# A change to a kernel

A Trainium2 kernel in raw Bass. Each change is traced through the code before it is run; then its result is given, and at the end why.

## The inputs

From the reference program:

~~~python
kernel_name = 'mk_adj_ffn_d1_adj_r2_03d0fb'
~~~

The reference program's inputs, by name, type and shape:

~~~text
x: float32 [4096, 256]
adj: int32 [4096, 4096]
L0_gnn_W_w: float32 [256, 256]
L0_gnn_W_b: float32 [256]
L0_gnn_a: float32 [64, 1]
L0_ffn_Wg: float32 [256, 8]
L0_ffn_bg: float32 [8]
L0_ffn_W1: float32 [8, 256, 1024]
L0_ffn_b1: float32 [8, 1024]
L0_ffn_W2: float32 [8, 1024, 256]
L0_ffn_b2: float32 [8, 256]
L0_ffn_Ws1: float32 [256, 1024]
L0_ffn_bs1: float32 [1024]
L0_ffn_Ws2: float32 [1024, 256]
L0_ffn_bs2: float32 [256]
~~~

## The kernel

This version passes the check below. Parts that the changes do not touch are left out, as marked.

~~~python
from contextlib import ExitStack
import math
import concourse.bass as bass
from concourse import mybir
F32 = mybir.dt.float32
F16 = mybir.dt.float16
F8 = mybir.dt.float8e4
I32 = mybir.dt.int32
U32 = mybir.dt.uint32
ALU = mybir.AluOpType
ACT = mybir.ActivationFunctionType
AX = mybir.AxisListType.X
RMAX = bass.bass_isa.ReduceOp.max
P = 128
N = 4096
D = 256
H = 8
HD = D // H
DC = D // P
NT = N // P
BI = 1024
NB = N // BI
IT = BI // P
VC = HD + 1
VW = 4 * VC
S0 = 2 * H
CW = S0 + D
NPAIR = NT // 2
MINUS_ONE = 0xB8
GJ = 4
NG = NT // GJ
ACT_T = [2, 2, 2, 3, 2, 2, 2, 3]
DVE_T = [GJ - n for n in ACT_T]
RING = 4
STAGE = 2
VSCALE = 256.0
STEP = 2.0 ** 40
BANK = 512
E = 8
K = 2
F = 1024
FC = F // P
EW = 8 * F
UNITS = 4 * (E + 1)
SLOT = 256
SUB = SLOT // P
SH_A = N // SLOT // 2
MOE_SLOTS = (K * N - E) // SLOT + E
SLOTS = 2 * SH_A + MOE_SLOTS
SH_B = SH_A + MOE_SLOTS
N_ROWS = SLOTS * SLOT
XS = 16.0
WS = 256.0
def rsqrt_refined(nc, done, y, t, v):
    done(nc.vector.reciprocal(y, y))
    done(nc.vector.tensor_tensor(t, y, y, ALU.mult))
    done(nc.vector.tensor_tensor(t, t, v, ALU.mult))
    done(nc.vector.tensor_scalar(t, t, -0.5, 1.5, ALU.mult, ALU.add))
    done(nc.vector.tensor_tensor(y, y, t, ALU.mult))
def gat(nc, ctx, hext, x, x_t, adj_t, w_t, w_n, b_w, a, w_all, s_dram, v_dram, d_dram, w16_dram, xs_dram):
    def sb(name, shape, dt=F32):
        return ctx.enter_context(nc.sbuf_tensor(name, shape, dt))
    def ps(name, shape):
        return ctx.enter_context(nc.psum_tensor(name, shape, F32))
    def sem(name):
        return ctx.enter_context(nc.semaphore(name))
    wext = sb("wext", [P, DC, CW])
    wn_sb = sb("wn_sb", [P, DC, D])
    acol = sb("acol", [P, 2])
# ... lines 70 to 72 left out
    bias = sb("bias", [P, CW])
# ... lines 74 to 77 left out
    rstd = sb("rstd", [P, NT])
# ... lines 79 to 83 left out
    dmxa = sb("dmxa", [P, H])
    dcol = sb("dcol", [P, H, 2, NT])
    fw = sb("fw", [P, 2, NT, H])
    ab = sb("ab", [P, 2, NT, H])
    lnc = sb("lnc", [P, 1])
# ... lines 89 to 96 left out
    VB = NT * 2 * VC * 4
    v32 = [flat[:, o:o + VB].bitcast(F32).rearrange("p (t s c) -> p t s c", s=2, c=VC) for o in (NT * BI, 0)]
    v_cur = sb("v_cur", [P, 2, NT, VW], F16)
    d_cur = sb("d_cur", [P, 2, 2, NT])
    s_cur = sb("s_cur", [P, 2, BI])
    comb = sb("comb", [P, 2, IT, 2, 2, VC])
    hp = hext[:, :, S0:CW]
    pw = sb("pw", [P, 2, IT, VC])
    den = sb("den", [P, NT, H])
    flag = sb("flag", [P, IT])
    fl = sb("fl", [P, IT, HD])
    HV = NT // 2 * 2 * VC
    wbuf = sb("wbuf", [P, 2 * HV])
    wf = wbuf[:, 0:F]
    w16 = wbuf[:, F:2 * F].bitcast(F16).rearrange("p (l c) -> p l c", l=2)
    zeros = sb("zeros", [P, 2 * D], F16)
    pv32 = wbuf[:, 0:HV].rearrange("p (t s c) -> p t s c", s=2, c=VC)
    pvb = wbuf[:, HV:2 * HV].bitcast(F16)
    pvb5 = pvb.rearrange("p (t s l c) -> p t s l c", s=2, l=2, c=VC)
    acc = [[ps(f"acc{q}{k}", [P, BANK]) for k in range(3)] for q in range(2)]
    aux = [ps(f"aux{k}", [P, BANK]) for k in range(2)]
    h_ps_buf = [acc[0][0], acc[0][1], acc[0][2], acc[1][0]]
    names = """w_in a_in ident_ok stats_ok var_ok std_ok h_ps h_ok sT_ps sT_ok wa_ps wa_ok dmx_ok dmxa_ok fw_in
        fw_ok v32_ok vhi_ok vb_ok vb_out pvch d_ok d_out hm_ps hm_ok dch pch ach conv_ok dve_t act_t m_ready pe_done
        comb_ok comb_free hp_ok hm_in settled z_ok z_out wf_in wch w16_out""".split()
    S = {n: sem(n) for n in names}
    x_in = [sem(f"x_in{k}") for k in range(4)]
    xt_in = [sem(f"xt_in{k}") for k in range(4)]
    x2_in = [sem(f"x2_in{k}") for k in range(2)]
    v_in = [sem(f"v_in{q}") for q in range(2)]
    st_out = [sem(f"st_out{k}") for k in range(2)]
    sc_in = [sem(f"sc_in{q}") for q in range(2)]
    adj_in = [sem(f"adj_in{k}") for k in range(STAGE)]
    XH = NT // 2
    x_again = [x_sb[:, k * XH:(k + 1) * XH, :] for k in range(2)]
    adj_v = adj_t.rearrange("b (n k) p i -> b n p k i", k=2)
    def acc_tile(q, it, a0, a1):
        o = (it % 3) * VW
        return acc[q][it // 3][:, o + a0:o + a1]
    def settle(eng):
        eng.sem_inc(S["settled"], 1)
    stage_f = [stage[:, k, :, :].bitcast(F32).rearrange("p a i -> p (a i)").rearrange("p (t d) -> p t d", d=D) for k in range(2)]
    V_ORDER = [2, 3, 4, 0, 5, 1, 6, 7]
    block = ctx.enter_context(nc.Block())
    @block.sync
    def _(sp):
        sp.dma_start(wn_sb[:, :, :], w_n.rearrange("(c p) n -> p c n", p=P)).then_inc(S["w_in"], 16)
        sp.dma_start(wext[:, :, S0:CW], w_t.rearrange("(c p) n -> p c n", p=P)).then_inc(S["w_in"], 16)
        for k in range(4):
            sp.dma_start(xt_sb[:, :, k * 1024:(k + 1) * 1024], x_t[:, :, k * 1024:(k + 1) * 1024].rearrange("c p n -> p c n")).then_inc(xt_in[k], 16)
            sp.dma_start(x_sb[:, k * 8:k * 8 + 8, :], x[k * 1024:(k + 1) * 1024, :].rearrange("(t p) d -> p t d", p=P)).then_inc(x_in[k], 16)
        def load_pair(b, n, k):
            sp.dma_start(stage[:, k, :, :], adj_v[bass.ds(b, 1), n].rearrange("a p k i -> (a p) k i")).then_inc(adj_in[k], 16)
        load_pair(0, 0, 0)
        load_pair(0, 1, 1)
        for n in range(2, NPAIR):
            sp.wait_ge(S["conv_ok"], n - 1)
            load_pair(0, n, n % 2)
            if n == 9:
                for k in range(2):
                    sp.wait_ge(st_out[k], 16 * (NT // 8))
                for q in range(2):
                    sp.dma_start(s_cur[:, q, :], s_dram[q:q + 1, 0:BI].broadcast_to([P, BI])).then_inc(sc_in[q], 16)
                sp.wait_ge(S["d_ok"], 1)
                sp.dma_start(d_dram.rearrange("h p c -> p h c"), dcol[:, :, :, :].rearrange("p h a t -> p h (a t)")).then_inc(S["d_out"], 16)
        sp.wait_ge(S["d_out"], 16)
        def step(b, h, masks_too, first_block=False):
            g = b * H + h
            if masks_too:
                for k in range(2):
                    sp.wait_ge(S["conv_ok"], g * 2 + NPAIR - 1 + k)
                    load_pair(b + 1, 2 * h + k, k)
            if b == NB - 1 and h >= H - 2 if isinstance(b, int) else False:
                return
            q, b2, h2 = h % 2, b + (h + 2) // H, (h + 2) % H
            if first_block:
                sp.wait_ge(S["vb_out"], 32 * (V_ORDER.index(h2) + 1))
            sp.wait_ge(S["pe_done"], g * NG + NG)
            sp.dma_start(v_cur[:, q, :, :].rearrange("p t c -> p (t c)"), v_dram[h2]).then_inc(v_in[q], 16)
            sp.dma_start(d_cur[:, q, :, :].rearrange("p a t -> p (a t)"), d_dram[h2]).then_inc(v_in[q], 16)
            sp.dma_start(s_cur[:, q, :], s_dram[h2:h2 + 1, bass.ds(b2 * BI, BI)].broadcast_to([P, BI])).then_inc(sc_in[q], 16)
        for h in range(H):
            step(0, h, True, True)
        with sp.Fori(1, NB - 1) as b:
            for h in range(H):
                step(b, h, True)
        for h in range(H):
            step(NB - 1, h, False)
            if h == 2:
                for k in range(2):
                    sp.dma_start(x_again[k], x[k * XH * P:(k + 1) * XH * P, :].rearrange("(t p) d -> p t d", p=P)).then_inc(x2_in[k], 16)
        sp.wait_ge(S["w16_out"], 16 * UNITS)
        sp.wait_ge(S["z_out"], 16)
    @block.gpsimd
    def _(pool):
        nc.gpsimd.memset(ident[:, :], 0.0).then_inc(S["pch"], 1)
        nc.gpsimd.memset(lnc[:, :], math.log(VSCALE)).then_inc(S["pch"], 1)
        nc.gpsimd.memset(ones[:, :], 1.0).then_inc(S["pch"], 1)
        pool.wait_ge(S["pch"], 3)
        nc.gpsimd.affine_select(out=ident[:, :], in_=ident[:, :], compare_op=ALU.not_equal, fill=1.0, base=0,
                                pattern=[[-1, P]], channel_multiplier=1).then_inc(S["ident_ok"], 1)
        nc.gpsimd.memset(zeros[:, :], 0.0).then_inc(S["z_ok"], 1)
        pool.wait_ge(S["dmx_ok"], 1)
        nc.gpsimd.partition_all_reduce(dmxa[:, :], dmx[:, :], P, RMAX).then_inc(S["dmxa_ok"], 1)
        nv = [0]
        def v_done(ins):
            nv[0] += 1
            ins.then_inc(S["pvch"], 1)
            pool.wait_ge(S["pvch"], nv[0])
        stored = [0]
        def build_v(h):
            for k in range(2):
                sl = slice(k * NT // 2, (k + 1) * NT // 2)
                if stored[0]:
                    pool.wait_ge(S["vb_out"], 16 * stored[0])
                for s in range(2):
                    f = fw[:, s, sl, h:h + 1]
                    nc.gpsimd.tensor_tensor(pv32[:, :, s, 0:HD], hp[:, sl, h * HD:(h + 1) * HD], f.broadcast_to([P, NT // 2, HD]), ALU.mult).then_inc(S["pvch"], 1)
                    nc.gpsimd.tensor_copy(pv32[:, :, s, HD:VC], f).then_inc(S["pvch"], 1)
                nv[0] += 4
                pool.wait_ge(S["pvch"], nv[0])
                v_done(nc.gpsimd.tensor_copy(pvb5[:, :, :, 0, :], pv32))
                v_done(nc.gpsimd.tensor_tensor(pvb5[:, :, :, 1, :], pv32, pvb5[:, :, :, 0, :], ALU.subtract))
                pool.dma_start(v_dram[h].rearrange("p (k c) -> k p c", k=2)[k], pvb).then_inc(S["vb_out"], 16)
                stored[0] += 1
        LINKS = 9
        def finish_head(b, h, q):
            g = b * H + h
            link = [0]
            def done(ins):
                link[0] += 1
                ins.then_inc(S["pch"], 1)
                pool.wait_ge(S["pch"], 3 + g * LINKS + link[0])
            pool.wait_ge(S["comb_ok"], g + 3)
            al = ab[:, 0, bass.ds(b * IT, IT), h:h + 1].broadcast_to([P, IT, VC])
            be = ab[:, 1, bass.ds(b * IT, IT), h:h + 1].broadcast_to([P, IT, VC])
            for s in range(2):
                done(nc.gpsimd.tensor_tensor(pw[:, s], comb[:, q, :, s, 0, :], comb[:, q, :, s, 1, :], ALU.add))
            done(nc.gpsimd.tensor_tensor(pw[:, 0], pw[:, 0], al, ALU.mult))
            done(nc.gpsimd.tensor_tensor(pw[:, 1], pw[:, 1], be, ALU.mult))
            done(nc.gpsimd.tensor_tensor(pw[:, 0], pw[:, 0], pw[:, 1], ALU.add))
            settle(pool)
            done(nc.gpsimd.tensor_scalar(flag[:, :], pw[:, 0, :, HD], 0.0, None, ALU.is_equal))
            done(nc.gpsimd.tensor_tensor(den[:, bass.ds(b * IT, IT), h], pw[:, 0, :, HD], flag[:, :], ALU.add))
            done(nc.gpsimd.tensor_tensor(fl[:, :, :], flag[:, :].rearrange("p (t o) -> p t o", o=1).broadcast_to([P, IT, HD]),
                                         hmean[:, h * HD:(h + 1) * HD].rearrange("p (o c) -> p o c", o=1).broadcast_to([P, IT, HD]), ALU.mult))
            done(nc.gpsimd.tensor_tensor(hp[:, bass.ds(b * IT, IT), h * HD:(h + 1) * HD], pw[:, 0, :, 0:HD], fl[:, :, :], ALU.add))
            pool.sem_inc(S["comb_free"], 1)
        def split_unit(u):
            if not isinstance(u, int) or u:
# ... lines 247 to 251 left out
            pool.wait_ge(S["wch"], u * 3 + 1)
            if not isinstance(u, int) or u:
                pool.wait_ge(S["w16_out"], u * 16)
            settle(pool)
            nc.gpsimd.tensor_copy(w16[:, 0, :], wf).then_inc(S["wch"], 1)
            pool.wait_ge(S["wch"], u * 3 + 2)
            nc.gpsimd.tensor_tensor(w16[:, 1, :], wf, w16[:, 0, :], ALU.subtract).then_inc(S["wch"], 1)
            pool.wait_ge(S["wch"], u * 3 + 3)
            pool.dma_start(w16_dram[bass.ds(u, 1)].rearrange("o p l c -> (o p) (l c)"), w16.rearrange("p l c -> p (l c)")).then_inc(S["w16_out"], 16)
        pool.wait_ge(S["fw_ok"], 4)
        pool.sem_inc(S["comb_free"], 1)
        build_v(V_ORDER[0])
        build_v(V_ORDER[1])
        pool.wait_ge(S["hm_ok"], 1)
        for h in range(H):
            for v in ([2, 3], [4, 5], [6], [7])[h] if h < 4 else []:
                build_v(V_ORDER[v])
            finish_head(0, h, h % 2)
            if h == 4:
                pool.wait_ge(S["z_ok"], 1)
                pool.dma_start(xs_dram[0:MOE_SLOTS * SLOT, :].rearrange("(p r) c -> p r c", p=P),
                               zeros[:, :].rearrange("p (o c) -> p o c", o=1).broadcast_to([P, MOE_SLOTS * SUB, 2 * D])).then_inc(S["z_out"], 16)
                pool.wait_ge(S["vb_out"], 16 * stored[0])
            for u in ([], [], [], [], [0, 1], [2, 3], [4, 5], [6, 7, 8])[h]:
                split_unit(u)
        with pool.Fori(1, NB) as b:
# ... lines 278 to 282 left out
    def _(pe):
# ... lines 284 to 287 left out
        for c in range(DC):
            for k in range(DC):
                nc.tensor.matmul(wa[:, c * S0:(c + 1) * S0], wn_sb[:, k, c * P:(c + 1) * P], ablk[:, k, :], start=(c == 0 and k == 0), stop=(k == DC - 1), skip_group_check=True)
        for k in range(DC):
            last = nc.tensor.matmul(wa[0:1, 2 * S0:3 * S0], bcol[:, k:k + 1], ablk[:, k, :], start=False, stop=(k == DC - 1), skip_group_check=True)
        last.then_inc(S["wa_ps"], 1)
        pe.wait_ge(S["wa_ok"], 2)
        nc.tensor.matmul(acc[0][0][:, 0:CW], ones[0:1, :], bext[:, :], start=True, stop=True)
        for c in range(DC):
            last = nc.tensor.matmul(acc[0][1][:, 0:CW], ones[:, :], wext[:, c, :], start=(c == 0), stop=(c == DC - 1))
        last.then_inc(S["wa_ps"], 1)
        pe.wait_ge(S["wa_ok"], 3)
        def transpose_scores(t):
            pe.wait_ge(S["h_ok"], t + 1)
            if t % 4 == 0 and t >= 8:
                pe.wait_ge(S["sT_ok"], t // 4 - 1)
            last = nc.tensor.transpose(aux[(t // 4) % 2][:, (t % 4) * P:(t % 4 + 1) * P], hext[:, t, 0:P], ident[:, :])
            if t % 4 == 3:
                last.then_inc(S["sT_ps"], 1)
        for t in range(NT):
            if t % 8 == 0:
                pe.wait_ge(xt_in[t // 8], 16)
            if t >= 4:
                pe.wait_ge(S["h_ok"], t - 3)
            for c in range(DC):
                last = nc.tensor.matmul(h_ps_buf[t % 4][:, 0:CW], xt_sb[:, c, t * P:(t + 1) * P], wext[:, c, :], start=(c == 0), stop=(c == DC - 1))
            last.then_inc(S["h_ps"], 1)
            if t >= 2:
                transpose_scores(t - 2)
        transpose_scores(NT - 2)
        transpose_scores(NT - 1)
        for t in range(NT):
            last = nc.tensor.matmul(acc[1][1][:, 0:D], ones[:, :], hp[:, t, :], start=(t == 0), stop=(t == NT - 1))
        last.then_inc(S["hm_ps"], 1)
        pe.wait_ge(S["hm_ok"], 1)
        def head(b, r, q, par):
            g = b * H + 2 * r + q
            pe.wait_ge(v_in[q], (b * (H // 2) + r) * 32 + 32)
            for n in range(NG):
                if n == 0:
                    pe.wait_ge(S["comb_ok"], g + 1)
                pe.wait_ge(S["m_ready"], g * NG + n + 1)
                settle(pe)
                for jj in range(GJ):
                    j = n * GJ + jj
                    slot = j % (RING * GJ)
                    for it in range(IT):
                        nc.tensor.matmul(acc_tile(q, it, 0, VW), m_ring[:, slot, it * P:(it + 1) * P], v_cur[:, q, j, :],
                                         start=(j == 0 and it % 3 == 0), stop=False, skip_group_check=True)
                        last = nc.tensor.matmul(acc_tile(q, it, 2 * VC, VW), mask[par][:, j, it * P:(it + 1) * P], v_cur[:, q, j, 2 * VC:VW],
                                                start=False, stop=(j == NT - 1), skip_group_check=True)
                last.then_inc(S["pe_done"], 1)
        with pe.Fori(0, NB, 2) as b:
            for par in range(2):
                with pe.Fori(0, H // 2) as r:
                    head(b + par, r, 0, par)
                    head(b + par, r, 1, par)
    @block.scalar
    def _(act):
        act.dma_start(bcol[:, :], b_w.rearrange("(c p) -> p c", p=P)).then_inc(S["w_in"], 16)
        act.dma_start(bext[:, S0:CW], b_w.rearrange("(a n) -> a n", a=1)).then_inc(S["w_in"], 16)
        for q in range(4):
            act.dma_start(acol[32 * q:32 * q + 32, :], a.rearrange("(s c) o -> c (s o)", s=2)).then_inc(S["a_in"], 16)
        def root(k):
            act.wait_ge(S["var_ok"], k + 1)
            nc.scalar.activation(rstd[:, k * 8:k * 8 + 8], var[:, k * 8:k * 8 + 8], ACT.Sqrt).then_inc(S["std_ok"], 1)
        for k in range(4):
            root(k)
        for k in range(NT // 4):
            act.wait_ge(S["sT_ps"], k + 1)
            if k >= 2:
                act.wait_ge(st_out[k % 2], 16 * (k // 2))
            nc.scalar.activation(st_sb[:, k % 2, :], aux[k % 2][0:H, :], ACT.Copy).then_inc(S["sT_ok"], 1)
            act.wait_ge(S["sT_ok"], k + 1)
            act.dma_start(s_dram[:, k * 4 * P:(k + 1) * 4 * P], st_sb[:, k % 2, :]).then_inc(st_out[k % 2], 16)
        act.wait_ge(S["fw_in"], 1)
        nc.scalar.activation(fw[:, 0], fw[:, 0], ACT.Exp, bias=lnc[:, :]).then_inc(S["fw_ok"], 1)
        nc.scalar.activation(fw[:, 1], fw[:, 1], ACT.Exp, bias=lnc[:, :]).then_inc(S["fw_ok"], 1)
        for h in range(2):
            act.wait_ge(S["v32_ok"], h + 1)
            v5 = v_cur[:, h, :, :].rearrange("p t (s l c) -> p t s l c", s=2, l=2)
            nc.scalar.activation(v5[:, :, :, 0, :], v32[h], ACT.Copy).then_inc(S["vhi_ok"], 1)
        act.wait_ge(S["fw_in"], 2)
        nc.scalar.activation(ab[:, :, :, :], ab[:, :, :, :], ACT.Exp).then_inc(S["fw_ok"], 1)
        act.wait_ge(S["hm_ps"], 1)
        nc.scalar.activation(hmean[:, :], acc[1][1][:, 0:D], ACT.Copy, scale=1.0 / N).then_inc(S["hm_ok"], 1)
        act.wait_ge(S["vb_ok"], 2)
        def head(g, r, q):
            act.wait_ge(v_in[q], r * 32 + 32)
            act.wait_ge(sc_in[q], r * 16 + 16)
            for n in range(NG):
                if isinstance(g, int) and g == 0:
                    if n >= RING:
                        act.wait_ge(S["pe_done"], n - RING + 1)
                else:
                    act.wait_ge(S["pe_done"], g * NG + n - RING + 1)
                settle(act)
                for jj in range(ACT_T[n]):
                    j = n * GJ + jj
                    nc.scalar.activation(m_ring[:, j % (RING * GJ), :], s_cur[:, q, :], ACT.Sigmoid,
                                         bias=d_cur[:, q, 1, j:j + 1], scale=STEP, saturate=False).then_inc(S["act_t"], 1)
        head(0, 0, 0)
        head(1, 0, 1)
        with act.Fori(1, NB * H // 2) as r:
            head(2 * r, r, 0)
            head(2 * r + 1, r, 1)
        for k in range(4):
            act.wait_ge(S["hm_in"], k + 1)
            nc.scalar.activation(stage_f[k % 2], stage_f[k % 2], ACT.Exp).then_inc(S["ach"], 1)
    @block.vector
    def _(dve):
        nd = [0]
        def done(ins):
            nd[0] += 1
            ins.then_inc(S["dch"], 1)
            dve.wait_ge(S["dch"], nd[0])
        dve.sem_inc(S["comb_ok"], 2)
        done(nc.vector.memset(ablk[:, :, :], 0.0))
        dve.wait_ge(S["a_in"], 64)
        for q in range(4):
            for c in range(DC):
                for s in range(2):
                    k = s * H + c * 4 + q
                    last = nc.vector.tensor_copy(ablk[32 * q:32 * q + 32, c, k:k + 1], acol[32 * q:32 * q + 32, s:s + 1])
        done(last)
        dve.sem_inc(S["wa_ok"], 1)
        def statistics(k):
            dve.wait_ge(x_in[k], 16)
            for t in range(k * 8, k * 8 + 8):
                nc.vector.bn_stats(stats[:, t, :], x_sb[:, t, :]).then_inc(S["stats_ok"], 1)
            dve.wait_ge(S["stats_ok"], k * 8 + 8)
            for t in range(k * 8, k * 8 + 8):
                last = nc.vector.bn_aggr(mv[:, t, :], stats[:, t, :])
            done(last)
            sl = slice(k * 8, k * 8 + 8)
            nc.vector.tensor_scalar(var[:, sl], mv[:, sl, 1], 1e-5, None, ALU.add).then_inc(S["var_ok"], 1)
        def refine(k):
            sl = slice(k * 8, k * 8 + 8)
            dve.wait_ge(S["std_ok"], k + 1)
            rsqrt_refined(nc, done, rstd[:, sl], tmp[:, sl], var[:, sl])
        dve.wait_ge(S["wa_ps"], 1)
        nc.vector.tensor_copy(wext[:, :, 0:S0], aux[0][:, 0:2 * S0].rearrange("p (c k) -> p c k", c=DC))
        nc.vector.tensor_copy(bext[:, 0:S0], aux[0][0:1, 2 * S0:3 * S0]).then_inc(S["wa_ok"], 1)
        for k in range(4):
            statistics(k)
        dve.wait_ge(S["wa_ps"], 2)
        nc.vector.tensor_copy(bias[:, :], acc[0][0][:, 0:CW])
        for c in range(DC):
            last = nc.vector.scalar_tensor_tensor(out=wext[:, c, :], in0=acc[0][1][:, 0:CW], scalar=-1.0 / D, in1=wext[:, c, :], op0=ALU.mult, op1=ALU.add)
        done(last)
        dve.sem_inc(S["wa_ok"], 1)
        refine(0)
        def convert(par, n, k, count):
            dve.wait_ge(adj_in[k], count)
            settle(dve)
            nc.vector.tensor_scalar(mask_u8[par][:, bass.ds(2 * n, 2), :], stage[:, k, :, :], 0, MINUS_ONE, ALU.not_equal, ALU.mult).then_inc(S["conv_ok"], 1)
        for k in range(4):
            for t in range(k * 8, k * 8 + 8):
                dve.wait_ge(S["h_ps"], t + 1)
                nc.vector.scalar_tensor_tensor(out=hext[:, t, :], in0=h_ps_buf[t % 4][:, 0:CW], scalar=rstd[:, t:t + 1], in1=bias[:, :], op0=ALU.mult, op1=ALU.add).then_inc(S["h_ok"], 1)
                if t >= 16 and t % 2:
                    n = (t - 16) // 2
                    convert(0, n, n % 2, n // 2 * 16 + 16)
            if k < 3:
                refine(k + 1)
        dve.wait_ge(S["h_ok"], NT)
        dst = hext[:, :, H:2 * H]
        nc.vector.tensor_reduce(dmx[:, :], dst.rearrange("p t h -> p h t"), AX, ALU.max).then_inc(S["dmx_ok"], 1)
        nc.vector.tensor_scalar(dcol[:, :, 0, :], dst.rearrange("p t h -> p h t"), -1.0, None, ALU.mult)
        nc.vector.tensor_scalar(dcol[:, :, 1, :], dst.rearrange("p t h -> p h t"), STEP, None, ALU.mult).then_inc(S["d_ok"], 1)
        dve.wait_ge(S["d_ok"], 1)
        nc.vector.tensor_copy(d_cur[:, :, :, :], dcol[:, 0:2, :, :])
        convert(0, 8, 0, 8 // 2 * 16 + 16)
        dve.wait_ge(S["dmxa_ok"], 1)
        dmb = dmxa[:, :].rearrange("p (o h) -> p o h", o=1).broadcast_to([P, NT, H])
        done(nc.vector.tensor_tensor(fw[:, 0], dst, dmb, ALU.subtract))
        done(nc.vector.tensor_scalar(fw[:, 1], fw[:, 0], 0.2, None, ALU.mult))
        dve.sem_inc(S["fw_in"], 1)
        done(nc.vector.tensor_tensor(ab[:, 0], hext[:, :, 0:H], dmb, ALU.add))
        done(nc.vector.tensor_scalar(ab[:, 1], ab[:, 0], -0.8, 0.0, ALU.mult, ALU.min))
        done(nc.vector.tensor_scalar(ab[:, 0], ab[:, 0], 0.8, 0.0, ALU.mult, ALU.min))
        dve.sem_inc(S["fw_in"], 1)
        dve.wait_ge(S["fw_ok"], 2)
        done(nc.vector.tensor_scalar(fw[:, 1], fw[:, 1], -1.0, None, ALU.mult))
        dve.sem_inc(S["fw_ok"], 1)
        def v_low(h):
            v5 = v_cur[:, h, :, :].rearrange("p t (s l c) -> p t s l c", s=2, l=2)
            dve.wait_ge(S["vhi_ok"], h + 1)
            nc.vector.tensor_tensor(v5[:, :, :, 1, :], v32[h], v5[:, :, :, 0, :], ALU.subtract).then_inc(S["vb_ok"], 1)
            dve.wait_ge(S["vb_ok"], h + 1)
            dve.sem_inc(v_in[h], 32)
        for h in range(2):
            for s in range(2):
                f = fw[:, s, :, h:h + 1]
                nc.vector.tensor_tensor(v32[h][:, :, s, 0:HD], hp[:, :, h * HD:(h + 1) * HD], f.broadcast_to([P, NT, HD]), ALU.mult)
                last = nc.vector.tensor_copy(v32[h][:, :, s, HD:VC], f)
            last.then_inc(S["v32_ok"], 1)
            for n in range(9 + 2 * h, 11 + 2 * h):
                convert(0, n, n % 2, n // 2 * 16 + 16)
            v_low(h)
        for n in range(13, NPAIR):
            convert(0, n, n % 2, n // 2 * 16 + 16)
        dve.wait_ge(S["conv_ok"], NPAIR)
        ms = m_ring.bitcast(U32)
        mk = [m.bitcast(U32) for m in mask]
        def evacuate(g, q):
            dve.wait_ge(S["pe_done"], g * NG + NG)
            if not (isinstance(g, int) and g == 0):
                dve.wait_ge(S["comb_free"], g)
            for k in range(3):
                t0, t1 = 3 * k, min(3 * k + 3, IT)
                last = nc.vector.tensor_copy(comb[:, q, t0:t1, :, :, :].rearrange("p t s l c -> p (t s l c)"), acc[q][k][:, 0:(t1 - t0) * VW])
            last.then_inc(S["comb_ok"], 1)
        def head(b, r, q, first=False):
            g = b * H + 2 * r + q
            par = b % 2
            dve.wait_ge(v_in[q], (b * (H // 2) + r) * 32 + 32)
            dve.wait_ge(sc_in[q], (b * (H // 2) + r) * 16 + 16)
            for n in range(NG):
                if first:
                    if n >= RING:
                        dve.wait_ge(S["pe_done"], n - RING + 1)
                else:
                    dve.wait_ge(S["pe_done"], g * NG + n - RING + 1)
                settle(dve)
                for jj in range(ACT_T[n], GJ):
                    j = n * GJ + jj
                    nc.vector.tensor_scalar(m_ring[:, j % (RING * GJ), :], s_cur[:, q, :], d_cur[:, q, 0, j:j + 1], None, ALU.is_gt, saturate=False).then_inc(S["dve_t"], 1)
                dve.wait_ge(S["dve_t"], g * sum(DVE_T) + sum(DVE_T[:n + 1]))
                dve.wait_ge(S["act_t"], g * sum(ACT_T) + sum(ACT_T[:n + 1]))
                j0 = (n * GJ) % (RING * GJ)
                nc.vector.tensor_tensor(ms[:, j0:j0 + GJ, :], ms[:, j0:j0 + GJ, :], mk[par][:, n * GJ:(n + 1) * GJ, :], ALU.bitwise_and).then_inc(S["m_ready"], 1)
                if n == 1 and not first:
                    evacuate(g - 1, 1 - q)
                if n in (4, 6) and b < NB - 1:
                    k = (n - 4) // 2
                    convert(1 - par, (2 * r + q) * 2 + k, k, g * 16 + (NPAIR // 2) * 16 + 16)
        for b in range(NB):
            if b == 0:
                head(0, 0, 0, True)
                head(0, 0, 1)
            with dve.Fori(int(b == 0), H // 2) as r:
                head(b, r, 0)
                head(b, r, 1)
            dve.wait_ge(S["conv_ok"], NPAIR + min(b + 1, NB - 1) * NPAIR)
        evacuate(NB * H - 1, 1)
        dve.wait_ge(S["comb_free"], NB * H + 1)
        done(nc.vector.reciprocal(den[:, :, :], den[:, :, :]))
        for k in range(4):
            sl = slice(8 * k, 8 * k + 8)
            h4 = hp[:, sl, :].rearrange("p t (h c) -> p t h c", h=H)
            done(nc.vector.tensor_tensor(h4, h4, den[:, sl, :].rearrange("p t (h o) -> p t h o", o=1).broadcast_to([P, 8, H, HD]), ALU.mult))
            if k >= 2:
                dve.wait_ge(S["hp_ok"], k - 1)
            nc.vector.tensor_scalar(stage_f[k % 2], hp[:, sl, :], 0.0, None, ALU.min).then_inc(S["hm_in"], 1)
            dve.wait_ge(x2_in[k // 2], 16)
            done(nc.vector.scalar_tensor_tensor(out=hp[:, sl, :], in0=hp[:, sl, :], scalar=0.0, in1=x_sb[:, sl, :], op0=ALU.max, op1=ALU.add))
            dve.wait_ge(S["ach"], k + 1)
            nc.vector.scalar_tensor_tensor(out=hp[:, sl, :], in0=stage_f[k % 2], scalar=-1.0, in1=hp[:, sl, :], op0=ALU.add, op1=ALU.add).then_inc(S["hp_ok"], 1)
def ffn(nc, ctx, x2, w_route, b_route, b1_all, b2_all, w16_dram, xs_dram, ys_dram, out_dram):
    def sb(name, shape, dt=F32):
        return ctx.enter_context(nc.sbuf_tensor(name, shape, dt))
    def ps(name, shape, dt=F32):
        return ctx.enter_context(nc.psum_tensor(name, shape, dt))
    def sem(name):
        return ctx.enter_context(nc.semaphore(name))
# ... lines 554 to 567 left out
    def temp(n, dt=F32):
        a = used[0]
        used[0] += 2 * n
        assert used[0] <= EW
        return w_sb[:, 5, a:a + 2 * n].bitcast(dt)
    def te(v):
        return v.rearrange("p (t e) -> p t e", e=E)
# ... lines 575 to 579 left out
    rstd, var, tmp = temp(NT), temp(NT), temp(NT)
# ... lines 581 to 597 left out
    S = {n: sem(n) for n in names}
    g_in = [sem(f"g_in{k}") for k in range(2)]
    def settle(eng):
        eng.sem_inc(S["settled2"], 1)
    def w_at(e, o, n):
        return w_flat[:, bass.ds(e * EW + o, n)] if not isinstance(e, int) else w_sb[:, e, o:o + n]
    def w1_at(e, c, l, f):
        return w_at(e, c * 2048 + l * 1024 + f * P, P)
    def w2_at(e, f, l):
        return w_at(e, (2 + f // 4) * 2048 + l * 1024 + (f % 4) * D, D)
    gbuf = w_sb[:, 0, :].bitcast(F32).rearrange("p (i j k d) -> p i j k d", i=2, j=4, d=D)
    def group(i):
        return [SUB * i + u for u in range(SUB)] + [NT // 2 + SUB * i + u for u in range(SUB)]
    block = ctx.enter_context(nc.Block())
    @block.sync
    def _(sp):
        sp.dma_start(wgf, w_route.rearrange("(c p) e -> p c e", p=P)).then_inc(S["cst_in"], 16)
        sp.dma_start(bg_sb, b_route.rearrange("(a e) -> a e", a=1).broadcast_to([P, E])).then_inc(S["cst_in"], 16)
        sp.dma_start(b1_sb[:, :], b1_all.rearrange("(g p) -> p g", p=P)).then_inc(S["cst_in"], 16)
        sp.dma_start(b2_sb[:, :, :], b2_all.rearrange("(a e) d -> a e d", a=1).broadcast_to([P, E + 1, D])).then_inc(S["cst_in"], 16)
        for e in [E] + list(range(5)):
            sp.dma_start(w_sb[:, e, :].rearrange("p (u c) -> p u c", u=4), w16_dram[4 * e:4 * e + 4].rearrange("u p l c -> p u (l c)")).then_inc(S["w_in"], 16)
        for k in range(4):
            sp.wait_ge(S["xlo_ok"], 2 * k + 2)
            row = MOE_SLOTS * SLOT + k * 8 * P
            sp.dma_start(xs_dram[row:row + 8 * P, :].rearrange("(t p) c -> p t c", p=P), xhl[:, 8 * k:8 * k + 8, :, :].rearrange("p t l d -> p t (l d)")).then_inc(S["xs_out"], 16)
        sp.wait_ge(S["xs_out"], 64)
        def load_slot(row):
            src = xs_dram[bass.ds(row * SLOT, SLOT), :].rearrange("(u p) c -> p u c", p=P)
            sp.dma_start(xs[:, :, :, :].rearrange("p u l d -> p u (l d)"), src).then_inc(S["xs_in"], 16)
        def store_slot(s):
            sp.wait_ge(S["y_ok"], s + 1)
            sp.dma_start(ys_dram[bass.ds((s - SH_A) * SLOT, SLOT), :].rearrange("(u p) d -> p u d", p=P), y_sb[:, :, :]).then_inc(S["y_out"], 16)
        sp.wait_ge(S["g_ps"], NT // 2)
        load_slot(MOE_SLOTS)
        with sp.Fori(0, SH_A - 1) as s:
            sp.wait_ge(S["t_done"], s + 1)
            load_slot(MOE_SLOTS + s + 1)
        sp.wait_ge(S["sc_done"], 16 * 2 * NT)
        sp.wait_ge(S["t_done"], SH_A)
        load_slot(0)
        for e in range(5, E):
            sp.dma_start(w_sb[:, e, :].rearrange("p (u c) -> p u c", u=4), w16_dram[4 * e:4 * e + 4].rearrange("u p l c -> p u (l c)")).then_inc(S["w_late"], 16)
        with sp.Fori(SH_A, SH_B - 1) as s:
            sp.wait_ge(S["t_done"], s + 1)
            load_slot(s - SH_A + 1)
            store_slot(s)
        sp.wait_ge(S["t_done"], SH_B)
        load_slot(SH_B)
        store_slot(SH_B - 1)
        with sp.Fori(SH_B, SLOTS - 1) as s:
            sp.wait_ge(S["t_done"], s + 1)
            load_slot(s + 1)
        for i in range(SH_A):
            sp.wait_ge(S["fin_ok"], i + 1)
            for t in (group(i)[0], group(i)[SUB]):
                sp.dma_start(out_dram[t * P:(t + SUB) * P, :].rearrange("(u p) d -> p u d", p=P), x2[:, t:t + SUB, :]).then_inc(S["fin_out"], 16)
        sp.wait_ge(S["fin_out"], 16 * 2 * SH_A)
    @block.gpsimd
    def _(pool):
        nc.gpsimd.memset(tri, 1.0).then_inc(S["z_cst"], 1)
        nc.gpsimd.memset(ones, 1.0).then_inc(S["z_cst"], 1)
        nc.gpsimd.memset(ident16[:, :], 0.0).then_inc(S["z_cst"], 1)
        pool.wait_ge(S["z_cst"], 3)
        nc.gpsimd.affine_select(out=tri, in_=tri, compare_op=ALU.is_gt, fill=0.0, base=0, pattern=[[1, P]], channel_multiplier=-1).then_inc(S["cst"], 1)
        nc.gpsimd.affine_select(out=ident16[:, :], in_=ident16[:, :], compare_op=ALU.not_equal, fill=1.0, base=0, pattern=[[-1, P]], channel_multiplier=1).then_inc(S["cst"], 1)
        nc.gpsimd.iota(iota_i, pattern=[[1, MOE_SLOTS]], base=0, channel_multiplier=0).then_inc(S["cst"], 1)
        pool.wait_ge(S["pos_ok"], 1)
        for t in range(NT):
            for k in range(2):
                nc.gpsimd.indirect_dma_start(out=xs_dram, out_offset=bass.IndirectOffsetOnAxis(ap=pos_i[:, k, t:t + 1], axis=0),
                                             in_=xhl[:, t, :, :].rearrange("p l d -> p (l d)"), in_offset=None).then_inc(S["sc_done"], 16)
        pool.wait_ge(S["y_out"], 16 * MOE_SLOTS)
        for i in range(SH_A):
            if i >= 2:
                pool.wait_ge(S["fin_ok"], i - 1)
            for j, t in enumerate(group(i)):
                for k in range(2):
                    nc.gpsimd.indirect_dma_start(out=gbuf[:, i % 2, j, k, :], out_offset=None, in_=ys_dram,
                                                 in_offset=bass.IndirectOffsetOnAxis(ap=pos_i[:, k, t:t + 1], axis=0)).then_inc(g_in[i % 2], 16)
# ... lines 678 to 707 left out
        def transposes(s):
            pe.wait_ge(S["xs_in"], s * 16 + 16)
            for l in range(2):
                for c in range(DC):
                    for u in range(SUB):
                        o = (l * DC + c) * SLOT + u * P
                        last = nc.tensor.transpose(ps_t[0][:, o:o + P], xs[:, u, l, c * P:(c + 1) * P], ident16[:, :])
            last.then_inc(S["t_done"], 1)
# ... lines 716 to 753 left out
    def _(act):
        def copy_pair(k):
            act.wait_ge(S["tr_ps"], k + 1)
            if k >= 2:
                act.wait_ge(S["g_ps"], k - 1)
            nc.scalar.activation(xtt[k % 2].rearrange("p u l c n -> p (u l c n)"), ps_t[k % 2][:, :], ACT.Copy).then_inc(S["tr_ok"], 1)
        def root(k):
            act.wait_ge(S["f_var"], k + 1)
            nc.scalar.activation(rstd[:, 8 * k:8 * k + 8], var[:, 8 * k:8 * k + 8], ACT.Sqrt).then_inc(S["f_std"], 1)
        root(0)
        for m in range(NT // 4):
            if m % 2 == 0 and m // 2 < 3:
                root(m // 2 + 1)
            act.wait_ge(S["xn_ok2"], m + 1)
            nc.scalar.activation(xhl[:, 4 * m:4 * m + 4, 0, :], xnf[:, m % 2, :, :], ACT.Copy).then_inc(S["xhi_ok"], 1)
            if m:
                copy_pair(2 * m - 2)
                copy_pair(2 * m - 1)
        copy_pair(NT // 2 - 2)
        copy_pair(NT // 2 - 1)
        act.wait_ge(S["gap_ok"], 1)
        nc.scalar.activation(gap, gap, ACT.Exp).then_inc(S["ex_ok"], 1)
        def copy_t(s):
            act.wait_ge(S["t_done"], s + 1)
            nc.scalar.activation(xt[:, :, :, :].rearrange("p l c n -> p (l c n)"), ps_t[0][:, :], ACT.Copy).then_inc(S["xt_ok2"], 1)
        def slot(s, e, more, first=False):
            for f in range(FC):
                if f % 2 == 0:
                    if not (first and f < 4):
                        act.wait_ge(S["conv"], s * 4 + f // 2 - 1)
                    act.wait_ge(S["h_ps2"], s * 4 + f // 2 + 1)
                    settle(act)
                o = e * FC + f
                bias = b1_sb[:, o:o + 1] if isinstance(o, int) else b1_sb[:, bass.ds(o, 1)]
                nc.scalar.activation(hf[:, f % 4, :], ps_h[f // 2][:, (f % 2) * SLOT:(f % 2 + 1) * SLOT], ACT.Relu, bias=bias, scale=XS / (XS * WS)).then_inc(S["relu_ok"], 1)
            if more:
                copy_t(s + 1)
        act.wait_ge(S["g_ps"], NT // 2)
        copy_t(0)
        act.wait_ge(S["rank_ps"], 1)
        slot(0, E, True, True)
        with act.Fori(1, SH_A) as s:
            slot(s, E, True)
        with act.Fori(SH_A, SH_B) as s:
            slot(s, act.value_load(emap[0:1, bass.ds(s - SH_A, 1)], min_val=0, max_val=E - 1), True)
        with act.Fori(SH_B, SLOTS - 1) as s:
            slot(s, E, True)
        slot(SLOTS - 1, E, False)
    @block.vector
    def _(dve):
        nd = [0]
        def done(ins):
            nd[0] += 1
            ins.then_inc(S["vch2"], 1)
            dve.wait_ge(S["vch2"], nd[0])
# ... lines 809 to 815 left out
        def low(m):
            dve.wait_ge(S["xhi_ok"], m + 1)
            nc.vector.tensor_tensor(xhl[:, 4 * m:4 * m + 4, 1, :], xnf[:, m % 2, :, :], xhl[:, 4 * m:4 * m + 4, 0, :], ALU.subtract).then_inc(S["xlo_ok"], 1)
# ... lines 819 to 831 left out
        for k in range(4):
# ... lines 833 to 838 left out
            done(last)
            nc.vector.tensor_scalar(var[:, sl], mv[:, sl, 1], 1e-5, None, ALU.add).then_inc(S["f_var"], 1)
            if k:
                normalise(k - 1)
# ... lines 843 to 849 left out
        def per_t(v):
            return v.rearrange("p (t o) -> p t o", o=1).broadcast_to([P, NT, E])
        def per_e(v, n=NT):
            return v.rearrange("p (o e) -> p o e", o=1).broadcast_to([P, n, E])
        scr_te = te(scr[:, 0:NT * E])
        done(nc.vector.scalar_tensor_tensor(out=logit, in0=ps_g[:, 0:NT * E].rearrange("p (t e) -> p t e", e=E), scalar=1.0 / (XS * WS), in1=per_e(bg_sb), op0=ALU.mult, op1=ALU.add))
        def first_best(one, best):
            done(nc.vector.tensor_reduce(best, logit, AX, ALU.max))
            done(nc.vector.tensor_tensor(scr_te, logit, per_t(best), ALU.is_equal))
            done(nc.vector.tensor_tensor(scr_te, scr_te, per_e(desc), ALU.mult))
            done(nc.vector.tensor_reduce(mark, scr_te, AX, ALU.max))
            done(nc.vector.tensor_tensor(one, scr_te, per_t(mark), ALU.is_equal))
# ... lines 862 to 865 left out
        dve.sem_inc(S["gap_ok"], 1)
        nc.vector.tensor_tensor(both, one0, one1, ALU.add).then_inc(S["both_ok"], 1)
        dve.wait_ge(S["ex_ok"], 1)
        done(nc.vector.tensor_scalar(wts[:, 0, :], gap, 1.0, None, ALU.add))
# ... lines 870 to 907 left out
        def split_hidden(s):
            for k in range(4):
                dve.wait_ge(S["relu_ok"], s * FC + 2 * k + 2)
                nc.vector.tensor_copy(hh[:, 0, 2 * k:2 * k + 2, :], hf[:, 2 * k % 4:2 * k % 4 + 2, :]).then_inc(S["hi_ok"], 1)
                dve.wait_ge(S["hi_ok"], s * 4 + k + 1)
                nc.vector.tensor_tensor(hh[:, 1, 2 * k:2 * k + 2, :], hf[:, 2 * k % 4:2 * k % 4 + 2, :], hh[:, 0, 2 * k:2 * k + 2, :], ALU.subtract).then_inc(S["conv"], 1)
# ... lines 914 to 935 left out
        def expert_of(m):
            return dve.value_load(emap[0:1, bass.ds(m, 1)], min_val=0, max_val=E - 1)
# ... lines 938 to 942 left out
        def add_experts(i):
            dve.wait_ge(g_in[i % 2], 16 * 8 * (i // 2 + 1))
            dve.wait_ge(S["y_ok"], SH_B + i + 1)
            for k in range(2):
                for j, t in enumerate(group(i)):
                    last = nc.vector.scalar_tensor_tensor(out=x2[:, t, :], in0=gbuf[:, i % 2, j, k, :], scalar=wts[:, k, t:t + 1], in1=x2[:, t, :], op0=ALU.mult, op1=ALU.add)
                if k == 0:
                    done(last)
            last.then_inc(S["fin_ok"], 1)
# ... lines 952 to 956 left out
def gat_moe_kernel(nc, x, x_t, adj_t, w_t, w_n, b_w, a, w_route, b_route, w_all, b1_all, b2_all, out):
    s_dram = nc.dram_tensor("s_dram", (H, N), F32, kind="Internal").ap()
    v_dram = nc.dram_tensor("v_dram", (H, P, NT * VW), F16, kind="Internal").ap()
    d_dram = nc.dram_tensor("d_dram", (H, P, 2 * NT), F32, kind="Internal").ap()
    w16_dram = nc.dram_tensor("w16_dram", (UNITS, P, 2, F), F16, kind="Internal").ap()
    xs_dram = nc.dram_tensor("xs_dram", (N_ROWS, 2 * D), F16, kind="Internal").ap()
    ys_dram = nc.dram_tensor("ys_dram", (MOE_SLOTS * SLOT, D), F32, kind="Internal").ap()
    with ExitStack() as outer:
        outer.enter_context(nc.allow_non_contiguous_dma(reason="biases and a few vectors of a hundred elements"))
        hext = outer.enter_context(nc.sbuf_tensor("hext", [P, NT, CW], F32))
        with ExitStack() as ctx:
            gat(nc, ctx, hext, x, x_t, adj_t, w_t, w_n, b_w, a, w_all, s_dram, v_dram, d_dram, w16_dram, xs_dram)
        with ExitStack() as ctx:
            ffn(nc, ctx, hext[:, :, S0:CW], w_route, b_route, b1_all, b2_all, w16_dram, xs_dram, ys_dram, out)
def kernel(x, adj, L0_gnn_W_w, L0_gnn_W_b, L0_gnn_a, L0_ffn_Wg, L0_ffn_bg, L0_ffn_W1, L0_ffn_b1, L0_ffn_W2, L0_ffn_b2,
           L0_ffn_Ws1, L0_ffn_bs1, L0_ffn_Ws2, L0_ffn_bs2):
    import numpy as np
    import concourse.bacc as bacc
    from concourse.bass_utils import run_bass_kernel_spmd
    def arr(v):
        return np.asarray(v)
    w1 = np.concatenate([arr(L0_ffn_W1), arr(L0_ffn_Ws1)[None]]).reshape(E + 1, DC, P, F)
    w2 = np.concatenate([arr(L0_ffn_W2), arr(L0_ffn_Ws2)[None]]).reshape(E + 1, 2, 4, P, D).transpose(0, 1, 3, 2, 4).reshape(E + 1, 2, P, F)
    arrays = {
        "x": arr(x), "x_t": arr(x).T.reshape(DC, P, N),
        "adj_t": arr(adj).T.reshape(NT, P, NB, BI).transpose(2, 0, 1, 3),
        "w_t": arr(L0_gnn_W_w).T, "w_n": arr(L0_gnn_W_w), "b_w": arr(L0_gnn_W_b), "a": arr(L0_gnn_a),
        "w_route": arr(L0_ffn_Wg), "b_route": arr(L0_ffn_bg),
        "w_all": np.concatenate([w1, w2], axis=1).reshape(UNITS, P, F),
        "b1_all": np.concatenate([arr(L0_ffn_b1).reshape(-1), arr(L0_ffn_bs1)]),
        "b2_all": np.concatenate([arr(L0_ffn_b2), arr(L0_ffn_bs2)[None]]),
    }
    arrays = {k: np.ascontiguousarray(v) for k, v in arrays.items()}
    nc = bacc.Bacc("TRN2", target_bir_lowering=False, num_devices=1)
    args = {k: nc.dram_tensor(k, v.shape, mybir.dt.from_np(v.dtype), kind="ExternalInput").ap() for k, v in arrays.items()}
    out = nc.dram_tensor("out", (N, D), F32, kind="ExternalOutput").ap()
# ... lines 993 to 996 left out
~~~

## The check

Each version is built for the chip and then run in the instruction-level simulator with its race detector on. The run must end, and the outputs must be finite and agree with the reference within bounds. A version can fail by a data race, a semaphore race, a deadlock, NaN or inf, wrong values, a read of memory that it has not written, or a refusal by the build. The simulator fills memory that was never written with NaN and refuses most reads of bytes that still belong to an earlier tile.

## Change 1, to the kernel above

~~~diff
--- before.py
+++ after.py
@@ -117,7 +117,7 @@
     aux = [ps(f"aux{k}", [P, BANK]) for k in range(2)]
     h_ps_buf = [acc[0][0], acc[0][1], acc[0][2], acc[1][0]]
     names = """w_in a_in ident_ok stats_ok var_ok std_ok h_ps h_ok sT_ps sT_ok wa_ps wa_ok dmx_ok dmxa_ok fw_in
-        fw_ok v32_ok vhi_ok vb_ok vb_out pvch d_ok d_out hm_ps hm_ok dch pch ach conv_ok dve_t act_t m_ready pe_done
+        fw_ok v32_ok vhi_ok vb_ok v_st vb_out pvch d_ok d_out hm_ps hm_ok dch pch ach conv_ok dve_t act_t m_ready pe_done
         comb_ok comb_free hp_ok hm_in settled z_ok z_out wf_in wch w16_out""".split()
     S = {n: sem(n) for n in names}
     x_in = [sem(f"x_in{k}") for k in range(4)]
@@ -136,7 +136,6 @@
     def settle(eng):
         eng.sem_inc(S["settled"], 1)
     stage_f = [stage[:, k, :, :].bitcast(F32).rearrange("p a i -> p (a i)").rearrange("p (t d) -> p t d", d=D) for k in range(2)]
-    V_ORDER = [2, 3, 4, 0, 5, 1, 6, 7]
     block = ctx.enter_context(nc.Block())
     @block.sync
     def _(sp):
@@ -150,16 +149,20 @@
         load_pair(0, 0, 0)
         load_pair(0, 1, 1)
         for n in range(2, NPAIR):
-            sp.wait_ge(S["conv_ok"], n - 1)
-            load_pair(0, n, n % 2)
-            if n == 9:
+            if n == 12:
                 for k in range(2):
                     sp.wait_ge(st_out[k], 16 * (NT // 8))
                 for q in range(2):
                     sp.dma_start(s_cur[:, q, :], s_dram[q:q + 1, 0:BI].broadcast_to([P, BI])).then_inc(sc_in[q], 16)
-                sp.wait_ge(S["d_ok"], 1)
-                sp.dma_start(d_dram.rearrange("h p c -> p h c"), dcol[:, :, :, :].rearrange("p h a t -> p h (a t)")).then_inc(S["d_out"], 16)
+            sp.wait_ge(S["conv_ok"], n - 1)
+            load_pair(0, n, n % 2)
+        sp.wait_ge(S["d_ok"], 1)
+        sp.dma_start(d_dram.rearrange("h p c -> p h c"), dcol[:, :, :, :].rearrange("p h a t -> p h (a t)")).then_inc(S["d_out"], 16)
+        sp.wait_ge(S["vb_ok"], 2)
+        for q in range(2):
+            sp.dma_start(v_dram[q], v_cur[:, q, :, :].rearrange("p t c -> p (t c)")).then_inc(S["v_st"], 16)
         sp.wait_ge(S["d_out"], 16)
+        sp.wait_ge(S["v_st"], 32)
         def step(b, h, masks_too, first_block=False):
             g = b * H + h
             if masks_too:
@@ -169,8 +172,8 @@
             if b == NB - 1 and h >= H - 2 if isinstance(b, int) else False:
                 return
             q, b2, h2 = h % 2, b + (h + 2) // H, (h + 2) % H
-            if first_block:
-                sp.wait_ge(S["vb_out"], 32 * (V_ORDER.index(h2) + 1))
+            if first_block and h2 >= 2:
+                sp.wait_ge(S["vb_out"], 32 * (h2 - 1))
             sp.wait_ge(S["pe_done"], g * NG + NG)
             sp.dma_start(v_cur[:, q, :, :].rearrange("p t c -> p (t c)"), v_dram[h2]).then_inc(v_in[q], 16)
             sp.dma_start(d_cur[:, q, :, :].rearrange("p a t -> p (a t)"), d_dram[h2]).then_inc(v_in[q], 16)
@@ -207,15 +210,18 @@
         def build_v(h):
             for k in range(2):
                 sl = slice(k * NT // 2, (k + 1) * NT // 2)
+                for s in range(2):
+                    f = fw[:, s, sl, h:h + 1]
+                    nc.gpsimd.tensor_tensor(pv32[:, :, s, 0:HD], hp[:, sl, h * HD:(h + 1) * HD], f.broadcast_to([P, NT // 2, HD]), ALU.mult).then_inc(S["pvch"], 1)
+                    nc.gpsimd.tensor_copy(pv32[:, :, s, HD:VC], f).then_inc(S["pvch"], 1)
                 if stored[0]:
                     pool.wait_ge(S["vb_out"], 16 * stored[0])
                 for s in range(2):
                     f = fw[:, s, sl, h:h + 1]
-                    nc.gpsimd.tensor_tensor(pv32[:, :, s, 0:HD], hp[:, sl, h * HD:(h + 1) * HD], f.broadcast_to([P, NT // 2, HD]), ALU.mult).then_inc(S["pvch"], 1)
-                    nc.gpsimd.tensor_copy(pv32[:, :, s, HD:VC], f).then_inc(S["pvch"], 1)
-                nv[0] += 4
+                    nc.gpsimd.tensor_tensor(pvb5[:, :, s, 0, 0:HD], hp[:, sl, h * HD:(h + 1) * HD], f.broadcast_to([P, NT // 2, HD]), ALU.mult).then_inc(S["pvch"], 1)
+                    nc.gpsimd.tensor_copy(pvb5[:, :, s, 0, HD:VC], f).then_inc(S["pvch"], 1)
+                nv[0] += 8
                 pool.wait_ge(S["pvch"], nv[0])
-                v_done(nc.gpsimd.tensor_copy(pvb5[:, :, :, 0, :], pv32))
                 v_done(nc.gpsimd.tensor_tensor(pvb5[:, :, :, 1, :], pv32, pvb5[:, :, :, 0, :], ALU.subtract))
                 pool.dma_start(v_dram[h].rearrange("p (k c) -> k p c", k=2)[k], pvb).then_inc(S["vb_out"], 16)
                 stored[0] += 1
@@ -258,14 +264,15 @@
             nc.gpsimd.tensor_tensor(w16[:, 1, :], wf, w16[:, 0, :], ALU.subtract).then_inc(S["wch"], 1)
             pool.wait_ge(S["wch"], u * 3 + 3)
             pool.dma_start(w16_dram[bass.ds(u, 1)].rearrange("o p l c -> (o p) (l c)"), w16.rearrange("p l c -> p (l c)")).then_inc(S["w16_out"], 16)
+        pool.wait_ge(S["fw_ok"], 3)
+        pool.sem_inc(S["comb_free"], 1)
+        build_v(2)
+        build_v(3)
         pool.wait_ge(S["fw_ok"], 4)
-        pool.sem_inc(S["comb_free"], 1)
-        build_v(V_ORDER[0])
-        build_v(V_ORDER[1])
         pool.wait_ge(S["hm_ok"], 1)
         for h in range(H):
-            for v in ([2, 3], [4, 5], [6], [7])[h] if h < 4 else []:
-                build_v(V_ORDER[v])
+            if h < H - 4:
+                build_v(h + 4)
             finish_head(0, h, h % 2)
             if h == 4:
                 pool.wait_ge(S["z_ok"], 1)
@@ -344,16 +351,16 @@
                     head(b + par, r, 1, par)
     @block.scalar
     def _(act):
+        act.dma_start(acol[:, :], a).then_inc(S["a_in"], 16)
         act.dma_start(bcol[:, :], b_w.rearrange("(c p) -> p c", p=P)).then_inc(S["w_in"], 16)
         act.dma_start(bext[:, S0:CW], b_w.rearrange("(a n) -> a n", a=1)).then_inc(S["w_in"], 16)
-        for q in range(4):
-            act.dma_start(acol[32 * q:32 * q + 32, :], a.rearrange("(s c) o -> c (s o)", s=2)).then_inc(S["a_in"], 16)
         def root(k):
             act.wait_ge(S["var_ok"], k + 1)
             nc.scalar.activation(rstd[:, k * 8:k * 8 + 8], var[:, k * 8:k * 8 + 8], ACT.Sqrt).then_inc(S["std_ok"], 1)
-        for k in range(4):
-            root(k)
+        root(0)
         for k in range(NT // 4):
+            if k % 2 == 0 and k < 6:
+                root(k // 2 + 1)
             act.wait_ge(S["sT_ps"], k + 1)
             if k >= 2:
                 act.wait_ge(st_out[k % 2], 16 * (k // 2))
@@ -403,7 +410,7 @@
             dve.wait_ge(S["dch"], nd[0])
         dve.sem_inc(S["comb_ok"], 2)
         done(nc.vector.memset(ablk[:, :, :], 0.0))
-        dve.wait_ge(S["a_in"], 64)
+        dve.wait_ge(S["a_in"], 16)
         for q in range(4):
             for c in range(DC):
                 for s in range(2):
@@ -428,8 +435,7 @@
         dve.wait_ge(S["wa_ps"], 1)
         nc.vector.tensor_copy(wext[:, :, 0:S0], aux[0][:, 0:2 * S0].rearrange("p (c k) -> p c k", c=DC))
         nc.vector.tensor_copy(bext[:, 0:S0], aux[0][0:1, 2 * S0:3 * S0]).then_inc(S["wa_ok"], 1)
-        for k in range(4):
-            statistics(k)
+        statistics(0)
         dve.wait_ge(S["wa_ps"], 2)
         nc.vector.tensor_copy(bias[:, :], acc[0][0][:, 0:CW])
         for c in range(DC):
@@ -437,19 +443,21 @@
         done(last)
         dve.sem_inc(S["wa_ok"], 1)
         refine(0)
+        CONV_T = 12
         def convert(par, n, k, count):
             dve.wait_ge(adj_in[k], count)
             settle(dve)
             nc.vector.tensor_scalar(mask_u8[par][:, bass.ds(2 * n, 2), :], stage[:, k, :, :], 0, MINUS_ONE, ALU.not_equal, ALU.mult).then_inc(S["conv_ok"], 1)
-        for k in range(4):
-            for t in range(k * 8, k * 8 + 8):
-                dve.wait_ge(S["h_ps"], t + 1)
-                nc.vector.scalar_tensor_tensor(out=hext[:, t, :], in0=h_ps_buf[t % 4][:, 0:CW], scalar=rstd[:, t:t + 1], in1=bias[:, :], op0=ALU.mult, op1=ALU.add).then_inc(S["h_ok"], 1)
-                if t >= 16 and t % 2:
-                    n = (t - 16) // 2
-                    convert(0, n, n % 2, n // 2 * 16 + 16)
-            if k < 3:
-                refine(k + 1)
+        for t in range(NT):
+            dve.wait_ge(S["h_ps"], t + 1)
+            nc.vector.scalar_tensor_tensor(out=hext[:, t, :], in0=h_ps_buf[t % 4][:, 0:CW], scalar=rstd[:, t:t + 1], in1=bias[:, :], op0=ALU.mult, op1=ALU.add).then_inc(S["h_ok"], 1)
+            if t % 8 == 3 and t < NT - 8:
+                statistics(t // 8 + 1)
+            if t % 8 == 7 and t < NT - 1:
+                refine(t // 8 + 1)
+            if t >= CONV_T and t % 2:
+                n = (t - CONV_T) // 2
+                convert(0, n, n % 2, n // 2 * 16 + 16)
         dve.wait_ge(S["h_ok"], NT)
         dst = hext[:, :, H:2 * H]
         nc.vector.tensor_reduce(dmx[:, :], dst.rearrange("p t h -> p h t"), AX, ALU.max).then_inc(S["dmx_ok"], 1)
@@ -457,7 +465,6 @@
         nc.vector.tensor_scalar(dcol[:, :, 1, :], dst.rearrange("p t h -> p h t"), STEP, None, ALU.mult).then_inc(S["d_ok"], 1)
         dve.wait_ge(S["d_ok"], 1)
         nc.vector.tensor_copy(d_cur[:, :, :, :], dcol[:, 0:2, :, :])
-        convert(0, 8, 0, 8 // 2 * 16 + 16)
         dve.wait_ge(S["dmxa_ok"], 1)
         dmb = dmxa[:, :].rearrange("p (o h) -> p o h", o=1).broadcast_to([P, NT, H])
         done(nc.vector.tensor_tensor(fw[:, 0], dst, dmb, ALU.subtract))
@@ -482,12 +489,9 @@
                 nc.vector.tensor_tensor(v32[h][:, :, s, 0:HD], hp[:, :, h * HD:(h + 1) * HD], f.broadcast_to([P, NT, HD]), ALU.mult)
                 last = nc.vector.tensor_copy(v32[h][:, :, s, HD:VC], f)
             last.then_inc(S["v32_ok"], 1)
-            for n in range(9 + 2 * h, 11 + 2 * h):
-                convert(0, n, n % 2, n // 2 * 16 + 16)
+            n = 10 + h
+            convert(0, n, n % 2, n // 2 * 16 + 16)
             v_low(h)
-        for n in range(13, NPAIR):
-            convert(0, n, n % 2, n // 2 * 16 + 16)
-        dve.wait_ge(S["conv_ok"], NPAIR)
         ms = m_ring.bitcast(U32)
         mk = [m.bitcast(U32) for m in mask]
         def evacuate(g, q):
@@ -507,6 +511,9 @@
                 if first:
                     if n >= RING:
                         dve.wait_ge(S["pe_done"], n - RING + 1)
+                    for m in ([], [12, 13], [14], [15], [], [], [], [])[n]:
+                        convert(0, m, m % 2, m // 2 * 16 + 16)
+                    dve.wait_ge(S["conv_ok"], (0, 12, 14, 15, 16, 16, 16, 16)[n] if n else 12)
                 else:
                     dve.wait_ge(S["pe_done"], g * NG + n - RING + 1)
                 settle(dve)
@@ -980,7 +987,7 @@
     arrays = {
         "x": arr(x), "x_t": arr(x).T.reshape(DC, P, N),
         "adj_t": arr(adj).T.reshape(NT, P, NB, BI).transpose(2, 0, 1, 3),
-        "w_t": arr(L0_gnn_W_w).T, "w_n": arr(L0_gnn_W_w), "b_w": arr(L0_gnn_W_b), "a": arr(L0_gnn_a),
+        "w_t": arr(L0_gnn_W_w).T, "w_n": arr(L0_gnn_W_w), "b_w": arr(L0_gnn_W_b), "a": np.tile(arr(L0_gnn_a).reshape(2, HD).T, (P // HD, 1)),
         "w_route": arr(L0_ffn_Wg), "b_route": arr(L0_ffn_bg),
         "w_all": np.concatenate([w1, w2], axis=1).reshape(UNITS, P, F),
         "b1_all": np.concatenate([arr(L0_ffn_b1).reshape(-1), arr(L0_ffn_bs1)]),
~~~

### Trace

1. The hunks, in order.
 - Names: semaphore `v_st` is added; `V_ORDER` is removed.
 - SP prologue: the `s_cur` loads move from after load 9 to before load 12. The `d_dram` store moves behind the loads. New stores copy `v_cur[:, q]` to `v_dram[q]`, with a wait on `v_st`.
 - SP `step`: the `vb_out` threshold becomes `32 * (h2 - 1)`, for h2 >= 2 only.
 - `build_v`: `pv32` is filled before the `vb_out` wait, and the F16 high half in `pvb5` is computed directly; `nv` grows by 8.
 - Pool order: `fw_ok` 3, heads 2 and 3, `fw_ok` 4, then `h + 4` per head.
 - ACT: one `acol` load; the roots are interleaved.
 - DVE: `a_in` 16; statistics, refine and convert are spread over the h loop, with `CONV_T = 12`. Converts 10 and 11 sit beside v32, and converts 12 to 15 inside the first head.
 - Host: `a` is tiled to [128, 2].

2. The `acol` layout. `reshape(2, HD).T` is [32, 2], and tiling by `P // HD` = 4 gives [128, 2]. Row 32q+c, column s holds a[32s+c], which is what four loads of `"(s c) o -> c (s o)"` gave. One DMA adds 16, and `dve.wait_ge(S["a_in"], 16)` asks for that full count. The other ACT loads still feed `w_in`. Values and count agree.

3. Can ACT's interleaved roots block the h loop?
 - k=0: `root(1)` needs `var_ok` 2, from `statistics(1)` at DVE t=3. This needs `h_ps` 4; PE reaches `transpose_scores(8)`, its first `sT_ok` wait, only in its iteration 10. `refine(1)` at t=7 needs `std_ok` 2, which ACT gives before any `sT_ps` wait.
 - k=2: `root(2)` needs `statistics(2)` at t=11, so `h_ps` 12. PE's iteration 10 has `transpose_scores(8)`, which wants `sT_ok` 1, from ACT k=0. `transpose_scores(12)` wants 2, from k=1. Neither lies behind `root(2)`.
 - k=4: `root(3)` needs t=19, hence `transpose_scores(16)`, which wants `sT_ok` 3, from k=2. `refine(3)` at t=23 wants `std_ok` 4, after k=3, whose transposes 12 to 15 finish in PE iteration 17.
 The conditions give statistics 1, 2, 3 and refines 1, 2, 3. Each rstd slice is refined before its first t (8, 16, 24). No cycle.

4. Do early converts overwrite `x_sb` or `xt_sb`, whose declarations are left out? The two take 32 KiB each, as does each mask. hext (34816), masks (65536), stage and ring (32768), v_cur (16896), s_cur (8192), comb and wbuf (16896) already make 175104 bytes, so 65536 more do not fit in about 208 KiB; some overlap is likely.
 `x_again` refills `x_sb` during block 3, while PE reads mask[1], so `x_sb` cannot lie on mask[1]; it can lie on mask[0]. In that layout convert n covers x tiles 2n and 2n+1, 1024 bytes each. New converts run at t=13+2n. Statistics 3 reads tiles 24 to 31 at t=19, before the convert of that trip; converts 0 to 2 have touched tiles 0 to 5. Statistics 1 and 2 come before convert 0. The load of tiles 24 to 31 is waited through `x_in[3]`, and convert 12 comes much later.

5. Could mask[0] be `xt_sb` instead? Then convert 6 at t=25 would cover xt tiles 24 to 27, with only 26 matmul tiles known done, which would be a race. The room count pairs two inputs with two masks, and `x_sb` belongs with mask[0] by the block 3 refill. That puts `xt_sb` off mask[0]. The exact declaration is not printed, so a small risk stays.

6. Convert coverage. t=13,15,...,31 gives n=0 to 9. The v32 loop gives 10 and 11; the first head gives [12, 13], [14], [15]: sixteen, each once. Counts: n=12 waits `adj_in[0]` for 112, the seventh load of that stage slot. Load n waits `conv_ok` n-1, so each slot has one load in flight.

7. Does the new SP order stall these? Loads 2 to 11 need at most `conv_ok` 10, reached at t=31. Before load 12, SP wants both `st_out` at 64: four stores each from ACT, with no need for converts 12 on. Load 12 wants 11, load 13 wants 12, both met before the first head. Load 14 wants 13 (convert 12), and load 15 wants 14 (convert 13). DVE at n=1 issues 12 and 13, at n=2 14, at n=3 15. No circular wait.

8. Are masks ready at each AND? Group n uses pairs 2n and 2n+1. Waits are 12, 12, 14, 15, then 16. Groups 0 to 5 need at most 12, groups 6 and 7 need 14 and 16. PE reads the same mask after `m_ready`, issued after that wait. The removed `wait_ge(S["conv_ok"], NPAIR)` is replaced from n=4 on.

9. The `v_dram` stores. SP waits `vb_ok` 2. v_low(h) waited `vhi_ok`, so ACT's high half and DVE's low half are both complete. `v_st` 32 is the full count of the two DMAs, awaited before any `v_cur` reload. PE reading `v_cur` meanwhile is a read beside a read. Heads 0 and 1 return at steps 6 and 7, reading DRAM after `v_st`. Heads 2 to 7 are stored in order, 32 each: h2=2 asks 32, h2=7 asks 192, and pool makes 12 stores, 192. `d_out` 16 still precedes every `d_cur` load.

10. Is `fw_ok` 3 unambiguous? ACT gives 1 and 2; DVE gives one after `fw_ok` 2 and its negation, and ACT's `ab` exp gives the last. ACT reaches `ab` only after `v32_ok` 1 and 2, which DVE raises after its own increment. So 3 is always DVE's, with fw final. Pool reads `ab` only after `fw_ok` 4 and overwrites hp only after `hm_ok`.

11. `build_v`. The early writes touch `pv32`, wbuf floats 0 to 1055; its last reader, the subtract, was awaited by `v_done`. The DMA reads `pvb`, floats from 1056, still guarded by `vb_out`. Eight increments match `nv[0] += 8`. Operands are [P, 16, 32] and [P, 16, 1], all SBUF, legal for GpSimd. The high half is the F16 rounding of the same product, and the low half subtracts what was stored. The GPSIMD page warns that its cores do not wait for one another; here every op stays in its own partitions, and dependent ones wait on `pvch`.

12. Pool cycle over heads? `build_v(4)` precedes `finish_head(0, 0)`. Step h needs head h+2, built before `finish_head(0, h-1)`. For h=3, head 5 follows finish 0, which needs evacuate(0) in head 1. `evacuate(2)` wants `comb_free` 2, given after finish 0. `split_unit`, partly left out, starts at h=4, after the last build and a wait on all stores. It closes.

13. Forecast. No fault is found. The riskiest new access is convert's early write to mask[0] beside statistics on `x_sb`; `if t % 8 == 3 and t < NT - 8` puts the last read at t=19, ahead of the converts of tiles 24 to 31. What remains is the unprinted placement of step 5. The version is expected to pass.

Verdict before the run: it passes the check (chance of passing: 86 in 100).

### Result

The version passed the check.

## Why change 1 passed

A near version deadlocked:

~~~text
DeadlockException: Deadlock detected!
simulate(): machine quiescent with 10 timeline(s) still parked — deadlock:
  Core 0: SP waits for PL, PL waits for DVE, DVE waits for SP.
  The program has branches, so an instruction said to be still to come may never run.
  Core 0: SP is stuck at I-108 (EventSemaphore, just before kernel.py:178): vb_out (Sem120) is 128 and must be >= 1024. PL I-641 (DMACopy, kernel.py:226) would add 16, but comes 20 instructions after I-609, where PL is stuck; 3 more instructions would add to it.
[cut]
~~~

From that version to this one:

~~~diff
--- before.py
+++ after.py
@@ -174,5 +174,5 @@
             q, b2, h2 = h % 2, b + (h + 2) // H, (h + 2) % H
             if first_block and h2 >= 2:
-                sp.wait_ge(S["vb_out"], 32 * ((h2 - 2) + 32))
+                sp.wait_ge(S["vb_out"], 32 * (h2 - 1))
             sp.wait_ge(S["pe_done"], g * NG + NG)
             sp.dma_start(v_cur[:, q, :, :].rearrange("p t c -> p (t c)"), v_dram[h2]).then_inc(v_in[q], 16)
~~~

The new `vb_out` wait is the place that breaks most easily. Pool builds heads 2 to 7 in order, two DMAs of 16 each: 32 per head, 12 stores, 192 in all. `sp.wait_ge(S["vb_out"], 32 * (h2 - 1))` asks 32 for head 2 and 192 for head 7. Before Pool refills `pvb` for a store it waits `vb_out` for `16 * stored[0]`, the full total of all earlier stores, so each threshold means that both halves landed. Heads 0 and 1 come from `v_cur` and are covered by `v_st` 32.

The near version asks `32 * ((h2 - 2) + 32)`, which is 1024 at h2=2, above anything Pool can ever post. The message shows `vb_out` at 128: eight stores, heads 2 to 5. Pool is then likely in `finish_head(0, 1)`, which needs `comb_ok` 4 from DVE's `evacuate(1)` in head 2; DVE needs the `v_in` and `sc_in` that SP has not issued. The four remaining stores would give only 192.

The rule, that a wait must be reachable by increments not behind it, comes from the code and the message. In the passing version head h+2 is built by loop trip h-2, before the finish that could wait on its load. The early mask converts also passed, but their overlay is not printed.

On a chip. No chip run of this version is shown, and a pass in the simulator leaves that open.

The trace in hindsight. The forecast was right. Steps 9 and 12 decided it: 32 for h2=2, 192 for h2=7, 12 stores, and heads built ahead of the finishes that need them. Steps 4 and 5 inferred from a space sum and the block 3 refill where `x_sb` and `xt_sb` lie; those declarations are left out, so this was a guess. The simulator pass settles that no flagged conflict arises there, not the layout itself. Step 12 touches `split_unit`, partly left out, but its call position is printed. The overlay of `v32` in `flat` was not examined.

To carry over. When a change rebuilds the order in which a producer stores its results, recompute each consumer threshold as increments per item times items finished, compare the last one with the producer's total, and check that the needed stores do not sit behind a wait on that consumer.
